# A change to a kernel

A Trainium2 kernel in raw Bass. Each change is traced through the code before it is run; then its result is given, and at the end why.

## The inputs

From the reference program:

~~~python
kernel_name = 'mk_early_fusion_d2_tok_img1024_r4_f9e221'
~~~

The reference program's inputs, by name, type and shape:

~~~text
x: float32 [64, 3, 96, 96]
txt: float32 [64, 32, 256]
L0_tok_W: float32 [256, 768]
L0_tok_b: float32 [256]
L0_tok_cls_token: float32 [1, 1, 256]
L0_tok_pos_embed: float32 [1, 37, 256]
L0_attn_Wk: float32 [256, 256]
L0_attn_bk: float32 [256]
L0_attn_Wq: float32 [256, 256]
L0_attn_bq: float32 [256]
L0_attn_Wv: float32 [256, 256]
L0_attn_bv: float32 [256]
L0_attn_Wp: float32 [256, 256]
L0_attn_bp: float32 [256]
L0_ffn_W1: float32 [1024, 256]
L0_ffn_b1: float32 [1024]
L0_ffn_W2: float32 [256, 1024]
L0_ffn_b2: float32 [256]
L1_attn_B_w: float32 [128, 256]
L1_attn_C_w: float32 [256, 128]
L1_attn_log_A: float32 [128]
L1_attn_D_param: float32 [256]
L1_ffn_router_w: float32 [256, 8]
L1_ffn_w0_kernel: float32 [8, 256, 1368]
L1_ffn_w1_kernel: float32 [8, 256, 1368]
L1_ffn_wo_kernel: float32 [8, 1368, 256]
~~~

## The kernel

This version passes the check below. Parts that the changes do not touch are left out, as marked.

~~~python
from contextlib import ExitStack
import concourse.bass as bass
from concourse import mybir
F32 = mybir.dt.float32
F32R = mybir.dt.float32r
BF16 = mybir.dt.bfloat16
U32 = mybir.dt.uint32
ALU = mybir.AluOpType
ACT = mybir.ActivationFunctionType
AX = mybir.AxisListType.X
P = 128
B = 64
NPATCH = 36
NTXT = 32
L = 1 + NPATCH + NTXT
D = 256
KD = D // P
NTOK = B * L
SEQ = 4
T = SEQ * L
NCH = B // SEQ
TT = 92
TPC = T // TT
NTILE = NTOK // TT
G = 8
TPG = NTILE // G
GSEQ = B // G
PD = 768
KP = PD // P
GP = GSEQ * NPATCH
F = 1024
KF = F // P
NS = 128
E = 8
# ... lines 35 to 37 left out
NH = len(HT)
# ... lines 39 to 47 left out
QEPS = 1e-5
SCALE = float(D) ** -0.5
MASKED = -1e30
ROUND = 12582912.0
# ... lines 52 to 55 left out
def fixed(c):
    return isinstance(c, int)
def fusion_kernel(nc, patches, txt, cls, pos0, pos, tok_b, w_patch, w_k, w_q, w_vT, w_p, b_k, b_q, b_v, b_p,
# ... lines 59 to 61 left out
    with ctx:
        def sem(name):
            return ctx.enter_context(nc.semaphore(name))
        def sbuf(stack, name, shape, dt=F32):
            return stack.enter_context(nc.sbuf_tensor(name, shape, dt))
        xrows = nc.dram_tensor("xrows", (NROW, ROW), F32).ap()
        idt = sbuf(ctx, "idt", [P, P])
        wst = sbuf(ctx, "wst", [P, 2 * KD, H])
        wost = sbuf(ctx, "wost", [P, NH, D])
        pre = ExitStack()
        h = sbuf(pre, "h", [TT, NTILE, D])
        xt = sbuf(pre, "xt", [TT, TPC, D])
        xhi = [sbuf(pre, f"xhi{u}", [P, KD, T], F32R) for u in range(2)]
        xlo = [sbuf(pre, f"xlo{u}", [P, KD, T], F32R) for u in range(2)]
        oT = sbuf(pre, "oT", [P, KD, T])
        st = sbuf(pre, "st", [TT, TPC, 6])
        mv = sbuf(pre, "mv", [TT, TPC, 2])
        ve = sbuf(pre, "ve", [TT, TPC])
        rstd = sbuf(pre, "rstd", [TT, TPC])
# ... lines 81 to 86 stand in the diff
        clo = sbuf(pre, "clo", [P, D], F32R)
        dmat = sbuf(pre, "dmat", [P, KD, P])
        dhi = sbuf(pre, "dhi", [P, KD, P], F32R)
        dlo = sbuf(pre, "dlo", [P, KD, P], F32R)
        at = sbuf(pre, "at", [P, L])
        lat = sbuf(pre, "lat", [P, 1])
        dpt = sbuf(pre, "dpt", [P, KD])
        bkt = sbuf(pre, "bkt", [P, KD])
        bqt = sbuf(pre, "bqt", [P, KD])
        bvt = sbuf(pre, "bvt", [P, KD])
# ... lines 97 to 100 left out
        gsum = sbuf(pre, "gsum", [P, 2])
        gam = sbuf(pre, "gam", [P, 2])
        ginv = sbuf(pre, "ginv", [P, 2])
# ... lines 104 to 106 left out
        upf = sbuf(pre, "upf", [TT, TT])
        up = sbuf(pre, "up", [TT, TT], BF16)
        ones = sbuf(pre, "ones", [TT, TT], BF16)
        tno = sbuf(pre, "tno", [TT, NTILE])
        layers = ExitStack()
        w1st = sbuf(layers, "w1st", [P, KD, F])
        w1q = sbuf(layers, "w1q", [P, KD, F], F32R)
        w2q = sbuf(layers, "w2q", [P, KF, D], F32R)
        khi = sbuf(layers, "khi", [P, KD, D], F32R)
        klo = sbuf(layers, "klo", [P, KD, D], F32R)
        qhi = sbuf(layers, "qhi", [P, KD, D], F32R)
        qlo = sbuf(layers, "qlo", [P, KD, D], F32R)
        vhi = sbuf(layers, "vhi", [P, KD, D], F32R)
        vlo = sbuf(layers, "vlo", [P, KD, D], F32R)
        bvx = sbuf(layers, "bvx", [P, KD, L])
        bvp = sbuf(layers, "bvp", [L, D])
        cosT = sbuf(layers, "cosT", [P, L])
        sinT = sbuf(layers, "sinT", [P, KD, L])
# ... lines 125 to 131 left out
        wplo = sbuf(embed_, "wplo", [P, KP, D], F32R)
        posb = sbuf(embed_, "posb", [P, KD, NPATCH])
        clst = sbuf(embed_, "clst", [P, KD])
        pos0t = sbuf(embed_, "pos0t", [P, KD])
        tokbt = sbuf(embed_, "tokbt", [P, KD])
# ... lines 137 to 143 stand in the diff
        vp = [sbuf(layers, f"vp{u}", [L, SEQ, D]) for u in range(2)]
        wm = sbuf(layers, "wm", [L, T])
        wa = sbuf(layers, "wa", [L, T])
        we = sbuf(layers, "we", [L, T])
        wl = sbuf(layers, "wl", [L, T])
# ... lines 149 to 154 left out
        shi = [sbuf(pre, f"shi{u}", [P, T], F32R) for u in range(2)]
        slo = [sbuf(pre, f"slo{u}", [P, T], F32R) for u in range(2)]
# ... lines 157 to 191 left out
        def psum(name):
            return ctx.enter_context(nc.psum_tensor(name, [P, 1024], F32))
        X, O, S, R = psum("X"), psum("O"), psum("S"), psum("R")
        def banks(t, n, m=P):
            return t[0:m, :].rearrange("p (k n) -> p k n", k=2)[:, :, 0:n]
# ... lines 197 to 206 stand in the diff
        lg_ps lg_taken tno_done rt rt_act rt_pe scattered xz_done
        w_load wo_load w_hi w_lo wo_hi wo_lo row0 row1 row2 gx_ps gx_hi gx_lo meta
        up_ps gl_done hm_done mhi_done mlo_done y_ps y_sb added settled""".split()
        s = {n: sem(n) for n in names}
        patch_loaded, txt_loaded, row_loaded = [s["patch0"], s["patch1"]], [s["txt0"], s["txt1"]], [s["row0"], s["row1"], s["row2"]]
# ... lines 212 to 223 stand in the diff
        def pipeline(e, body, first, end):
            for c in range(first):
                body(c, c % 2, c // 2)
            with e.Fori(first // 2, NCH // 2 - 1) as i:
                body(i * 2, 0, i)
# ... lines 229 to 231 left out
        def live(c, lag):
            return not fixed(c) or 0 <= c - lag < NCH
        def live_group(i, lag):
            return not fixed(i) or 0 <= i - lag < G
        def tiles(a, c, n=TPC):
            return a[:, c * n:(c + 1) * n, :] if fixed(c) else a[:, bass.ds(c * n, n), :]
        N_FIRST, N_LOADED = 6, 24
# ... lines 239 to 243 left out
        k_st, q_st, v_st, p_st = (wst_view(KD * D, KP * D + i * KD * D, KD) for i in range(4))
        c_st = wflat[:, 3584:3584 + D]
        b_st = wst_view(KD * NS, 3840, KD)
        w2_st = oflat[:, 0:KF * D].rearrange("p (k n) -> p k n", k=KF)
# ... lines 248 to 251 left out
        before = S[0:TT, 640:640 + TPG * 2 * E].rearrange("p (t e) -> p t e", e=2 * E)
# ... lines 253 to 256 left out
        def load_expert(sp, e):
# ... lines 258 to 261 left out
            full = NH - 1
# ... lines 263 to 275 left out
        def _(sp):
            for dst, src in ((idt[:], ident), (wst_view(1536, 0, KP), w_patch), (clst[:], cls), (pos0t[:], pos0),
                             (posb[:], pos), (tokbt[:], tok_b)):
                sp.dma_start(dst, src).then_inc(s["first_loaded"], 16)
            for g in range(2):
                sp.dma_start(pst[g][:], patches[g]).then_inc(patch_loaded[g], 16)
                sp.dma_start(tst[g], txt[g]).then_inc(txt_loaded[g], 16)
# ... lines 283 to 287 left out
            ):
                sp.dma_start(dst, src).then_inc(s["loaded"], 16)
            sp.dma_start(rev[:], revno).then_inc(s["loaded"], 16)
            sp.dma_start(upf[:], upper).then_inc(s["loaded"], 16)
            sp.dma_start(tno[:], tokno).then_inc(s["loaded"], 16)
            with sp.Fori(1, G // 2) as i:
                for u in range(2):
                    one = bass.ds(i * 2 + u, 1)
                    sp.wait_ge(s["elo_done"], i * 2 + (u - 1))
                    sp.dma_start(pst[u][:], patches[one].rearrange("a p b n -> (a p) b n")).then_inc(patch_loaded[u], 16)
                    sp.wait_ge(s["e_txt"], i * 2 + (u - 1))
                    sp.dma_start(tst[u], txt[one].rearrange("a p k b n -> (a p) k b n")).then_inc(txt_loaded[u], 16)
            sp.wait_ge(s["zero_ready"], 2)
            sp.dma_start(xrows.rearrange("(p a) n -> p a n", p=P),
# ... lines 302 to 307 stand in the diff
                sp.dma_start(out.rearrange("(t p) n -> p t n", p=TT)[:, bass.ds(c * TPC, TPC), :],
                             tiles(h, c)).then_inc(s["h_out"], 16)
            sp.wait_ge(s["scattered"], 16 * 2 * NTILE)
            sp.wait_ge(s["h_out"], 16 * NCH)
            for j in range(NJ):
                load_rows(sp, 0, j)
            with sp.Fori(0, E - 1) as e:
                sp.wait_ge(s["w_lo"], e * NH + NH)
                sp.wait_ge(s["wo_lo"], e * NH + NH)
                load_expert(sp, e + 1)
                for j in range(NJ):
                    sp.wait_ge(s["gx_ps"], e * NJ + j + 1)
                    sp.wait_ge(s["meta"], e * NJ + j + 1)
                    load_rows(sp, e + 1, j)
            sp.wait_ge(s["h_out"], 16 * NCH)
            sp.wait_ge(s["added"], 16 * ST * NJ * E)
        def ln_stats(dve, n, c):
# ... lines 325 to 330 stand in the diff
                i = nc.vector.bn_aggr(mv[:, t, :], st[:, t, :])
            i.then_inc(s["mv_done"], 1)
# ... lines 333 to 340 stand in the diff
                dve.wait_ge(s["xT_done"], n)
            for t in range(TPC):
                i = nc.vector.tensor_scalar(xt[:, t, :], tiles(h, c)[:, t, :], mv[:, t, 0:1], rstd[:, t:t + 1],
                                            ALU.subtract, ALU.mult)
            i.then_inc(s["xn_done"], 1)
        def ln_transpose(pe, n):
            pe.wait_ge(s["xn_done"], n + 1)
            for t in range(TPC):
                for k in range(KD):
                    i = nc.tensor.transpose(banks(X, T)[:, k, t * TT:(t + 1) * TT], xt[:, t, k * P:(k + 1) * P],
                                            idt[0:TT, 0:TT])
            i.then_inc(s["xT_done"], 1)
        def ln_hi(act, n, u):
            act.wait_ge(s["xT_done"], n + 1)
            nc.scalar.activation(xhi[u][:], banks(X, T), ACT.Copy).then_inc(s["hi_done"], 1)
        def ln_lo(dve, n, u):
            dve.wait_ge(s["hi_done"], n + 1)
            nc.vector.tensor_tensor(xlo[u][:], banks(X, T), xhi[u][:].bitcast(F32), ALU.subtract).then_inc(s["lo_done"], 1)
        def add_back(dve, r, c):
            dve.wait_ge(s["res_tr"], r + 1)
            nc.vector.tensor_tensor(tiles(h, c), tiles(h, c), tok3(X), ALU.add).then_inc(s["res_added"], 1)
        def back_transpose(pe, r, n):
            pe.wait_ge(s["res_sb"], r + 1)
            pe.wait_ge(s["lo_done"], n + 1)
# ... lines 365 to 368 left out
        def mm3(o, ahi, alo, xh, xl, start, stop):
            nc.tensor.matmul(o, ahi, xh, start=start, stop=False)
            nc.tensor.matmul(o, ahi, xl, start=False, stop=False)
            return nc.tensor.matmul(o, alo, xh, start=False, stop=stop)
        @block.tensor
        def _(pe):
# ... lines 375 to 388 left out
            def embed(g, u, first, last):
# ... lines 390 to 412 left out
            nc.tensor.matmul(R[:, 512:514], onesf[:], gsum[:], start=True, stop=True).then_inc(s["set_pe"], 1)
# ... lines 414 to 474 left out
            def ffn(c, u, first, last):
                n = c + NCH
                pe.wait_ge(s["lo_done"], n + 1)
                for f in range(KF):
                    if f >= 4 or not first:
                        pe.wait_ge(s["f_relu"], c * KF + f - 3)
# ... lines 481 to 486 left out
                    if f == 1:
                        pe.wait_ge(s["res_added"], NCH if fixed(c) and c < 2 else NCH + c - 2)
# ... lines 489 to 495 left out
                if last:
                    for f in range(KF):
                        down(c, f)
                        if f == 0:
                            pe.wait_ge(s["res_added"], NCH + c - 1)
# ... lines 501 to 515 stand in the diff
                if not (fixed(c) and c == 0):
                    pe.wait_ge(s["rx_done"], c)
                for t in range(TPC):
                    for k in range(KD):
                        i = nc.tensor.transpose(banks(R, T)[:, k, t * TT:(t + 1) * TT], rxt[:, t, k * P:(k + 1) * P],
# ... lines 521 to 531 left out
            def count_tokens(g):
                pe.wait_ge(s["rt"], g * RT_ALL + RT_CHOICES)
                nc.tensor.matmul(before, up[:], m16[:], start=True, stop=False)
                for t in range(TPG - 1):
                    n = TPG - 1 - t
                    nc.tensor.matmul(before[:, t + 1:, :], ones[:], m16[:, t:t + 1, :].to_broadcast([TT, n, 2 * E]),
                                     start=False, stop=t == TPG - 2)
                for t in range(TPG):
                    i = nc.tensor.matmul(counts, ones[:], m16[:, t, 0:E], start=t == 0, stop=t == TPG - 1)
# ... lines 541 to 546 stand in the diff
                        pe.wait_ge(s["s_scan"], c)
                    for k in range(KD):
                        i = mm3(state_ps, bhi[:, k, :], blo[:, k, :], xhi[u][:, k, :], xlo[u][:, k, :],
# ... lines 550 to 563 stand in the diff
                    back_transpose(pe, 2 * NCH + c - 2, n + 1 if live(c, -1) else 3 * NCH - 1)
                if live(c, 3):
                    router_transpose(c - 3)
                if live(c, 4):
# ... lines 568 to 573 stand in the diff
                if not first:
                    pe.wait_ge(s["gx_lo"], e * NJ + j)
                n = CHUNKS[j][1]
                for t, (a0, a) in enumerate(slot_tiles(n)):
# ... lines 578 to 581 left out
            pe.wait_ge(s["rt"], G * RT_ALL)
            pe.sem_inc(s["y_ps"], 1)
            gx_transpose(0, 0, True)
            def expert(e, last):
                for j, (_, n) in enumerate(CHUNKS):
                    q = e * NJ + j
                    pe.wait_ge(s["gx_lo"], q + 1)
                    for i, (h0, hn) in enumerate(HT):
# ... lines 590 to 592 left out
                        for w in range(2):
                            for k in range(KD):
                                ins = mm3(banks((S, R)[i % 2], n, hn)[:, w, :], whi[:, w * KD + k, h0:h0 + hn],
                                          wlo[:, w * KD + k, h0:h0 + hn], gxhi[j][:, k, 0:n], gxlo[j][:, k, 0:n],
                                          k == 0, k == KD - 1)
                        ins.then_inc(s["up_ps"], 1)
# ... lines 599 to 602 left out
                    for t, (a0, a) in enumerate(slot_tiles(n)):
                        pe.wait_ge(s["y_sb"], q * ST + (ST, ST - 1, ST + 1)[t])
                        o = O[0:a, (t % 2) * 512:(t % 2) * 512 + D]
                        for i, (h0, hn) in enumerate(HT):
# ... lines 607 to 613 left out
                            ins = nc.tensor.matmul(o, ll, wohi[0:hn, i, :], start=False, stop=i == NH - 1)
                        ins.then_inc(s["y_ps"], 1)
# ... lines 616 to 619 left out
        def _(act):
            act.preload_act_table_set("natural_log_exp_and_others")
            act.wait_ge(s["first_loaded"], 16 * N_FIRST)
            nc.scalar.activation(wphi[:], wp_st, ACT.Copy).then_inc(s["wp_hi"], 1)
            def embed_out(g):
                for c, src in enumerate((X, O)):
                    act.wait_ge(s["e_tr"], g * 2 + c + 1)
                    nc.scalar.activation(tiles(h, g * 2 + c), tok3(src), ACT.Copy).then_inc(s["e_h"], 1)
            def embed(g, u, first, last):
                act.wait_ge(patch_loaded[u], (g - u) * 8 + 16 if not fixed(g) else 16 * (g // 2 + 1))
                if not (fixed(g) and g < 2):
                    act.wait_ge(s["e_ps"], g - 1)
                nc.scalar.activation(ehi[u][:], pst[u][:], ACT.Copy).then_inc(s["ehi_done"], 1)
                if not (fixed(g) and g < 2):
                    embed_out(g - 2)
# ... lines 635 to 652 stand in the diff
                if not (fixed(r) and r == 0):
                    act.wait_ge(s["res_tr"], r)
                if bias is None:
                    i = nc.scalar.activation(oT[:], banks(O, T), ACT.Copy)
# ... lines 657 to 660 left out
            def attention(c, u, first, last):
                for z, src, bias, ps_done, z_done, rot in (
                        (zk, S, bkt, s["k_ps"], s["zk_done"], s["kR_done"]), (zq, R, bqt, s["q_ps"], s["zq_done"], s["qR_done"])):
                    act.wait_ge(ps_done, c + 1)
                    if not first:
                        act.wait_ge(rot, c)
                    for m in range(KD):
                        i = nc.scalar.activation(z[:, m, :], banks(src, T)[:, m, :], ACT.Identity, bias=bias[:, m:m + 1])
                    i.then_inc(z_done, 1)
# ... lines 670 to 675 stand in the diff
                nc.scalar.activation(wa[:], wm[:], ACT.Abs).then_inc(s["wa_done"], 1)
                act.wait_ge(s["wa_done"], c + 1)
                nc.scalar.activation(we[:], wa[:], ACT.Exp, scale=-1.0).then_inc(s["we_done"], 1)
                act.wait_ge(s["we_done"], c + 1)
                nc.scalar.activation(wl[:], we[:], ACT.Ln, bias=1.0).then_inc(s["wl_done"], 1)
# ... lines 681 to 683 left out
            def ffn(c, u, first, last):
# ... lines 685 to 687 left out
                for f in range(KF):
                    act.wait_ge(s["f_ps"], c * KF + f + 1)
                    if f >= 4 or not first:
                        act.wait_ge(s["f_split"], c * KF + f - 3)
                    nc.scalar.activation(rf[f % 4][:], quarter[f % 4][:, 0:T], ACT.Relu, bias=b1t[:, f:f + 1])
                    if not first:
                        act.wait_ge(s["f_down"], (c - 1) * KF + f + 1)
                    nc.scalar.activation(hhi[:, f, :], quarter[f % 4][:, 0:T], ACT.Relu,
                                         bias=b1t[:, f:f + 1]).then_inc(s["f_relu"], 1)
                    if f == 1:
                        ln_hi(act, n + 1, 1 - u)
                if last:
                    result(NCH + c - 1, s["f_down"], c * KF, b2t)
                    result(NCH + c, s["f_down"], (c + 1) * KF, b2t)
# ... lines 702 to 714 stand in the diff
                        act.wait_ge(s["lg_ps"], c - 5)
                    nc.scalar.activation(xf[u][:], banks(R, T), ACT.Copy).then_inc(s["rx_done"], 1)
                if live(c, 1):
                    result(2 * NCH + c - 1, s["so_ps"], c, None)
                if u == 0 and live_group(half, ROUTE // 2):
                    g = half - ROUTE // 2
                    act.wait_ge(s["rt"], g * RT_ALL + 2)
                    nc.scalar.activation(r8[1][:], r8[0][:], ACT.Exp).then_inc(s["rt_act"], 1)
                if live(c, 3):
                    act.wait_ge(s["rnb_done"], c - 2)
                    if not (fixed(c) and c == 3):
                        act.wait_ge(s["rxT_done"], c - 3)
                    for dst, done in ((rxt[:], s["rxn_done"]), (tiles(rows, c - 3)[:, :, 0:D], s["rows_done"])):
                        for t in range(TPC):
# ... lines 729 to 734 stand in the diff
                nc.scalar.activation(whi[:, :, h0:h0 + hn], wst[:, :, h0:h0 + hn], ACT.Copy).then_inc(s["w_hi"], 1)
            act.wait_ge(s["scattered"], 16 * 2 * NTILE)
            act.wait_ge(s["h_out"], 16 * NCH)
            act.wait_ge(s["rt"], G * RT_ALL)
# ... lines 739 to 743 left out
            nc.scalar.activation(gxhi[0][:, :, 0:CHUNKS[0][1]], banks(X, CHUNKS[0][1]), ACT.Copy).then_inc(s["gx_hi"], 1)
            def expert(e, last):
                for j, (_, n) in enumerate(CHUNKS):
                    q = e * NJ + j
                    def hidden_hi(i):
                        hn = HT[i][1]
                        act.wait_ge(s["hm_done"], q * NH + i + 1 + NH)
                        nc.scalar.activation(mhi[0:hn, i, 0:n], hm[i % 2][0:hn, 0:n], ACT.Copy).then_inc(s["mhi_done"], 1)
# ... lines 752 to 773 left out
                    for t, (a0, a) in enumerate(slot_tiles(n)):
# ... lines 775 to 777 left out
                        nc.scalar.activation(ys[t][0:a, :], O[0:a, (t % 2) * 512:(t % 2) * 512 + D], ACT.Copy,
                                             scale=gate[j][0:a, t:t + 1]).then_inc(s["y_sb"], 1)
# ... lines 780 to 783 left out
        def _(dve):
            nc.vector.memset(mhalf[:], -0.5).then_inc(s["set_pool"], 1)
            nc.vector.memset(epst[:], EPS).then_inc(s["set_pool"], 1)
            nc.vector.memset(mone[:], -1.0).then_inc(s["set_pool"], 1)
            nc.vector.memset(onesf[:], 1.0).then_inc(s["set_pool"], 1)
            nc.vector.memset(ones[:], 1.0).then_inc(s["set_pool"], 1)
            dve.wait_ge(s["first_loaded"], 16 * N_FIRST)
            nc.vector.tensor_tensor(clst[:], clst[:], pos0t[:], ALU.add).then_inc(s["quant"], 1)
            nc.vector.tensor_tensor(posb[:], posb[:], tokbt[:].unsqueeze(2).to_broadcast([P, KD, NPATCH]),
                                    ALU.add).then_inc(s["quant"], 1)
            dve.wait_ge(s["quant"], 2)
# ... lines 795 to 798 left out
            nc.vector.tensor_tensor(wplo[:], wp_st, wphi[:].bitcast(F32), ALU.subtract).then_inc(s["wp_lo"], 1)
            def embed(g, u, first, last):
                def place_patches(g, u):
# ... lines 802 to 804 left out
                    for k in range(KD):
                        src = (S, R)[u][:, k * 512:k * 512 + GP].rearrange("p (b n) -> p b n", b=GSEQ)
                        i = nc.vector.tensor_tensor(emb[u][:, k, :, 1:1 + NPATCH], src,
                                                    posb[:, k:k + 1, :].to_broadcast([P, GSEQ, NPATCH]), ALU.add)
                    i.then_inc(s["e_emb"], 1)
                dve.wait_ge(s["ehi_done"], g + 1)
                nc.vector.tensor_tensor(elo[u][:], pst[u][:], ehi[u][:].bitcast(F32), ALU.subtract).then_inc(s["elo_done"], 1)
                if not first:
# ... lines 813 to 870 stand in the diff
                if not (fixed(c) and c < 2):
                    dve.wait_ge(s["ao_ps"], c - 1)
                nc.vector.tensor_tensor(vp[u][:], S[0:L, :].rearrange("p (b n) -> p b n", b=SEQ),
                                        bvp[:].unsqueeze(1).to_broadcast([L, SEQ, D]), ALU.add).then_inc(s["v_done"], 1)
                dve.wait_ge(s["w_ps"], c + 1)
                nc.vector.scalar_tensor_tensor(wm[:].rearrange("p (b l) -> p b l", b=SEQ),
                                               R[0:L, 0:T].rearrange("p (b l) -> p b l", b=SEQ), SCALE,
                                               msk[:].unsqueeze(1).to_broadcast([L, SEQ, L]),
                                               ALU.mult, ALU.add).then_inc(s["wm_done"], 1)
                if not first:
# ... lines 881 to 887 stand in the diff
            def ffn(c, u, first, last):
                n = c + NCH
                def split(f):
                    dve.wait_ge(s["f_relu"], c * KF + f + 1)
                    nc.vector.tensor_tensor(hlo[:, f, :], rf[f % 4][:], hhi[:, f, :].bitcast(F32),
                                            ALU.subtract).then_inc(s["f_split"], 1)
# ... lines 894 to 911 left out
            full = [TT, TPG, E]
# ... lines 913 to 916 left out
            def less_max(g):
                k = step(g, 1, V.tensor_reduce(r1[0][:], lg[:], AX, ALU.max))
                step(g, k, V.tensor_tensor(r8[0][:], lg[:], r1[0][:].unsqueeze(2).to_broadcast(full), ALU.subtract))
            def choose(g):
# ... lines 921 to 924 left out
                for choice in range(2):
                    src = r8[0] if choice == 0 else r8[2]
# ... lines 927 to 935 left out
            def take_counts(g):
                dve.wait_ge(s["rt_pe"], g + 1)
                k = step(g, RT_CHOICES + 1, V.tensor_scalar(cnt[:, 0, :], counts, float(CAP), None, ALU.min))
                step(g, k, V.tensor_copy(p16[:], before))
            def place(g):
# ... lines 941 to 953 left out
                k = step(g, k, V.scalar_tensor_tensor(t2[1][:], t2[1][:], BIG, t2[3][:], ALU.subtract, ALU.mult), k - 1)
                k = step(g, k, V.tensor_tensor(tiles(rows, g, TPG)[:, :, D + 1:], q16[:, :, 0:E], q16[:, :, E:], ALU.add), k - 1)
                k = step(g, k, V.tensor_scalar(tiles(slot, g, TPG), t2[1][:], BIG, None, ALU.add))
                assert k == RT_ALL + 1
# ... lines 958 to 963 stand in the diff
                        dve.wait_ge(s["s_lo"], c - 1)
                    for b in range(SEQ):
                        bs = slice(b * L, (b + 1) * L)
                        i = nc.vector.tensor_tensor_scan(hs[u][:, bs], at[:], state_ps[:, bs], 0.0, ALU.mult, ALU.add)
                    i.then_inc(s["s_scan"], 1)
# ... lines 969 to 1005 stand in the diff
            dve.wait_ge(s["scattered"], 16 * 2 * NTILE)
            dve.wait_ge(s["h_out"], 16 * NCH)
            def take_meta(e, j):
                dve.wait_ge(row_loaded[j], e * 32 + 32)
# ... lines 1010 to 1015 left out
            def gx_split(j, q):
                n = CHUNKS[j][1]
                dve.wait_ge(s["gx_hi"], q + 1)
                nc.vector.tensor_tensor(gxlo[j][:, :, 0:n], banks(X, n), gxhi[j][:, :, 0:n].bitcast(F32),
                                        ALU.subtract).then_inc(s["gx_lo"], 1)
            def split_w(e, i):
                h0, hn = HT[i]
                dve.wait_ge(s["w_hi"], e * NH + i + 1)
                nc.vector.tensor_tensor(wlo[:, :, h0:h0 + hn], wst[:, :, h0:h0 + hn],
                                        whi[:, :, h0:h0 + hn].bitcast(F32), ALU.subtract).then_inc(s["w_lo"], 1)
# ... lines 1026 to 1029 left out
            def expert(e, last):
                for j, (_, n) in enumerate(CHUNKS):
# ... lines 1032 to 1037 left out
                    for i, (h0, hn) in enumerate(HT):
# ... lines 1039 to 1044 left out
                        if j == 0:
                            dve.wait_ge(s["wo_hi"], e * NH + i + 1)
                            nc.vector.tensor_tensor(wolo[0:hn, i, :], wost[0:hn, i, :], wohi[0:hn, i, :].bitcast(F32),
                                                    ALU.subtract).then_inc(s["wo_lo"], 1)
# ... lines 1049 to 1061 left out
        def _(pool):
            nc.gpsimd.memset(zrow, 0.0).then_inc(s["zero_ready"], 1)
            pool.wait_ge(s["zero_ready"], 1)
            nc.gpsimd.memset(zrow[:, D:D + 1], BIG).then_inc(s["zero_ready"], 1)
            pool.wait_ge(s["set_pool"], 5)
            def embed(g, u, first, last):
                pool.wait_ge(txt_loaded[u], (g - u) * 8 + 16 if not fixed(g) else 16 * (g // 2 + 1))
                if not (fixed(g) and g < 2):
                    pool.wait_ge(s["e_tr"], g * 2 - 2)
                stand_alone(pool)
                for k in range(KD):
                    i = nc.gpsimd.tensor_copy(emb[u][:, k, :, 1 + NPATCH:], tst[u][:, k])
# ... lines 1074 to 1080 stand in the diff
            def ssm(c, u, half):
                if live_group(half, SCATTER // 2):
                    g = half - SCATTER // 2
                    pool.wait_ge(s["rt"], (g + 1) * RT_ALL)
                    pool.wait_ge(s["rows_done"], g * 2 + 2)
# ... lines 1086 to 1093 left out
                if live(c, 2):
# ... lines 1095 to 1098 left out
                    nc.gpsimd.tensor_tensor(rve[:], rmv[:, :, 1], epst[:], ALU.add).then_inc(s["rve_done"], 1)
                    nc.gpsimd.tensor_tensor(rmn[:], rmv[:, :, 0], mone[:], ALU.mult).then_inc(s["rmn_done"], 1)
# ... lines 1101 to 1104 left out
                    nc.gpsimd.tensor_tensor(rnb[:], rmn[:], rrstd[:], ALU.mult).then_inc(s["rnb_done"], 1)
# ... lines 1106 to 1169 left out
~~~

## The check

Each version is built for the chip and then run in the instruction-level simulator with its race detector on. The run must end, and the outputs must be finite and agree with the reference within bounds. A version can fail by a data race, a semaphore race, a deadlock, NaN or inf, wrong values, a read of memory that it has not written, or a refusal by the build. The simulator fills memory that was never written with NaN and refuses most reads of bytes that still belong to an earlier tile. The race detector takes semaphore waits and drains, with what follows from them, as order. Queue order serves between TensorE's matmuls and transposes, except in the row-tile case below; on another engine it does not order a compute instruction's write after an earlier compute instruction's read, whatever the distance. It also counts as data races, when nothing orders them, two engines on one PSUM bank and 32-partition quadrant, reads included; two matmuls from different row tiles of one tiling mode into one bank and quadrant; and two Pool instructions in which different Q7 cores both read or both write the same 16 partitions, the cores being counted from each operand's start partition. A wait on an engine's compute instruction covers its earlier compute instructions. Most reads of SBUF or PSUM bytes last written under another tensor's name are refused, padding included.

## Change 1, to the kernel above

~~~diff
--- before.py
+++ after.py
@@ -81,6 +81,8 @@
         mhalf = sbuf(pre, "mhalf", [TT, TPC])
         epst = sbuf(pre, "epst", [TT, TPC])
         mone = sbuf(pre, "mone", [TT, TPC])
+        mn = sbuf(pre, "mn", [TT, TPC])
+        nb = sbuf(pre, "nb", [TT, TPC])
         bhi = sbuf(pre, "bhi", [P, KD, NS], F32R)
         blo = sbuf(pre, "blo", [P, KD, NS], F32R)
         chi = sbuf(pre, "chi", [P, D], F32R)
@@ -137,7 +139,7 @@
         embed_.close()
         zk = sbuf(layers, "zk", [P, KD, T])
         zq = sbuf(layers, "zq", [P, KD, T])
-        ra = sbuf(layers, "ra", [P, KD, T])
+        ra = [sbuf(layers, f"ra{i}", [P, KD, T]) for i in range(2)]
         rb = sbuf(layers, "rb", [P, KD, T])
         kR = sbuf(layers, "kR", [P, KD, T])
         qR = sbuf(layers, "qR", [P, KD, T])
@@ -197,10 +199,10 @@
         def tok3(t):
             return t[0:TT, 0:TPC * D].rearrange("p (t n) -> p t n", t=TPC)
         quarter = [S[:, 0:512], S[:, 512:1024], R[:, 0:512], R[:, 512:1024]]
-        names = """first_loaded loaded patch0 patch1 txt0 txt1 set_hi set_gam set_dve set_act set_pe set_pool zero_ready quant passed
+        names = """first_loaded loaded gam_done ginv_done patch0 patch1 txt0 txt1 set_hi set_gam set_dve set_act set_pe set_pool zero_ready quant passed
         wp_hi wp_lo ehi_done elo_done e_ps e_emb e_txt e_tr e_h
-        bn_done mv_done ve_done rstd_done xn_done xT_done hi_done lo_done
-        k_ps q_ps v_ps zk_done zq_done rot_k rot_q kR_done qR_done v_done w_ps wm_done wa_done we_done wl_done
+        bn_done mv_done ve_done mn_done rstd_done nb_done xn_done xT_done hi_done lo_done
+        k_ps q_ps v_ps zk_done zq_done rk_cos rq_cos rot_k rot_q kR_done qR_done v_done w_ps wm_done wa_done we_done wl_done
         wp_done ao_ps f_ps f_relu f_split f_down s_ps s_scan s_hi s_lo so_ps
         res_sb res_tr res_added
         h_out rbn_done rmv_done rve_done rrs_done rmn_done rnb_done rxn_done rows_done rxT_done rx_done
@@ -212,12 +214,14 @@
         block = ctx.enter_context(nc.Block())
         def stand_alone(e):
             e.sem_inc(s["passed"], 1)
-        def chunks(e, body, n):
+        def chunks(e, body, n, before_last=None):
             body(0, 0, True, False)
             body(1, 1, False, False)
             with e.Fori(1, n // 2 - 1) as i:
                 body(i * 2, 0, False, False)
                 body(i * 2 + 1, 1, False, False)
+            if before_last:
+                before_last()
             body(n - 2, 0, False, False)
             body(n - 1, 1, False, True)
         ROUTE, SCATTER, END = 6, 8, NCH + 6
@@ -302,6 +306,8 @@
                          zrow.unsqueeze(1).to_broadcast([P, NROW // P, ROW])).then_inc(s["xz_done"], 16)
             sp.wait_ge(s["xz_done"], 16)
             sp.wait_ge(s["set_dve"], 3)
+            sp.wait_ge(s["set_pe"], 2)
+            sp.wait_ge(s["quant"], 2 + 6 * KF)
             load_expert(sp, 0)
             with sp.Fori(0, NCH) as c:
                 sp.wait_ge(s["res_added"], c + (2 * NCH + 1))
@@ -325,6 +331,8 @@
             for t in range(TPC):
                 i = nc.vector.bn_stats(st[:, t, :], tiles(h, c)[:, t, :])
             i.then_inc(s["bn_done"], 1)
+            if not (fixed(n) and n == 0):
+                dve.wait_ge(s["nb_done"], n)
             dve.wait_ge(s["bn_done"], n + 1)
             stand_alone(dve)
             for t in range(TPC):
@@ -333,8 +341,23 @@
         def ln_rstd(pool, n):
             pool.wait_ge(s["mv_done"], n + 1)
             nc.gpsimd.tensor_tensor(ve[:], mv[:, :, 1], epst[:], ALU.add).then_inc(s["ve_done"], 1)
+            nc.gpsimd.tensor_tensor(mn[:], mv[:, :, 0], mone[:], ALU.mult).then_inc(s["mn_done"], 1)
             pool.wait_ge(s["ve_done"], n + 1)
+            if not (fixed(n) and n == 0):
+                pool.wait_ge(s["xn_done"], n)
             nc.gpsimd.tensor_tensor(rstd[:], ve[:], mhalf[:], ALU.pow).then_inc(s["rstd_done"], 1)
+            pool.wait_ge(s["mn_done"], n + 1)
+            pool.wait_ge(s["rstd_done"], n + 1)
+            nc.gpsimd.tensor_tensor(nb[:], mn[:], rstd[:], ALU.mult).then_inc(s["nb_done"], 1)
+        def ln_norm_act(act, n, c):
+            act.wait_ge(s["nb_done"], n + 1)
+            act.wait_ge(s["xT_done"], n)
+            for t in range(TPC):
+                i = nc.scalar.activation(xt[:, t, :], tiles(h, c)[:, t, :], ACT.Identity,
+                                         scale=rstd[:, t:t + 1], bias=nb[:, t:t + 1])
+            i.then_inc(s["xn_done"], 1)
+        def ahead(c):
+            return c if not fixed(c) or c < NCH else c - NCH
         def ln_norm(dve, n, c):
             dve.wait_ge(s["rstd_done"], n + 1)
             if not (fixed(n) and n == 0):
@@ -501,15 +524,17 @@
                             back_transpose(pe, NCH + c - 1, n + 1)
                     pe.wait_ge(s["res_added"], NCH + c)
                     back_transpose(pe, NCH + c, n + 1)
+            pe.wait_ge(s["quant"], 2 + 6 * KF)
             chunks(pe, ffn, NCH)
-            def ssm_out(c, u):
-                pe.wait_ge(s["s_lo"], c + 1)
+            def skip_term(c, u):
                 pe.wait_ge(s["res_sb"], 2 * NCH + c)
                 for m in range(KD):
+                    mm3(banks(O, T)[:, m, :], dhi[:, m, :], dlo[:, m, :], xhi[u][:, m, :], xlo[u][:, m, :], True, False)
+            def state_term(c, u):
+                pe.wait_ge(s["s_lo"], c + 1)
+                for m in range(KD):
                     ms = slice(m * P, (m + 1) * P)
-                    o = banks(O, T)[:, m, :]
-                    mm3(o, chi[:, ms], clo[:, ms], shi[u][:], slo[u][:], True, False)
-                    i = mm3(o, dhi[:, m, :], dlo[:, m, :], xhi[u][:, m, :], xlo[u][:, m, :], False, True)
+                    i = mm3(banks(O, T)[:, m, :], chi[:, ms], clo[:, ms], shi[u][:], slo[u][:], False, True)
                 i.then_inc(s["so_ps"], 1)
             def router_transpose(c):
                 pe.wait_ge(s["rxn_done"], c + 1)
@@ -541,6 +566,9 @@
                 i.then_inc(s["rt_pe"], 1)
             def ssm(c, u, half):
                 n = c + 2 * NCH
+                if live(c, -1):
+                    pe.wait_ge(s["res_added"], 2 * NCH if fixed(c) and c < 2 else 2 * NCH + c - 2)
+                    ln_transpose(pe, n + 1)
                 if live(c, 0):
                     pe.wait_ge(s["lo_done"], n + 1)
                     if not (fixed(c) and c == 0):
@@ -550,14 +578,11 @@
                                 k == 0, k == KD - 1)
                     i.then_inc(s["s_ps"], 1)
                 if live(c, 1):
-                    ssm_out(c - 1, 1 - u)
+                    state_term(c - 1, 1 - u)
                 if u == 1 and live_group(half, ROUTE // 2):
                     if live(c, 5):
                         pe.wait_ge(s["lg_taken"], c - 4)
                     count_tokens(half - ROUTE // 2)
-                if live(c, -1):
-                    pe.wait_ge(s["res_added"], 2 * NCH if fixed(c) and c < 2 else 2 * NCH + c - 2)
-                    ln_transpose(pe, n + 1)
                 if live(c, 2):
                     if not live(c, -1):
                         pe.wait_ge(s["res_added"], 2 * NCH + c - 2)
@@ -568,6 +593,8 @@
                     if u == 1 and live_group(half, ROUTE // 2):
                         pe.wait_ge(s["rt"], (half - ROUTE // 2) * RT_ALL + RT_TAKEN)
                     logits(c - 4, u)
+                if live(c, 0):
+                    skip_term(c, u)
             pipeline(pe, ssm, ROUTE, END)
             def gx_transpose(e, j, first):
                 pe.wait_ge(row_loaded[j], e * 32 + 32)
@@ -635,18 +662,19 @@
                 if last:
                     embed_out(g - 1)
                     embed_out(g)
-            chunks(act, embed, G)
-            act.wait_ge(s["loaded"], 16 * N_LOADED)
-            act.wait_ge(s["set_dve"], 1)
-            nc.scalar.activation(w1q[:], w1st[:], ACT.Abs, accum_out=gsum[:, 0:1]).then_inc(s["set_gam"], 1)
-            nc.scalar.activation(w2q[:], w2_st, ACT.Abs, accum_out=gsum[:, 1:2]).then_inc(s["set_gam"], 1)
-            for dst, src in ((khi, k_st), (qhi, q_st), (bhi, b_st), (dhi, dmat[:])):
-                nc.scalar.activation(dst[:], src, ACT.Copy)
-            nc.scalar.activation(chi[:], c_st, ACT.Copy)
+            def split_weights():
+                act.wait_ge(s["loaded"], 16 * N_LOADED)
+                act.wait_ge(s["set_dve"], 1)
+                for dst, src in ((khi, k_st), (qhi, q_st), (bhi, b_st), (dhi, dmat[:])):
+                    nc.scalar.activation(dst[:], src, ACT.Copy)
+                nc.scalar.activation(chi[:], c_st, ACT.Copy).then_inc(s["set_hi"], 1)
+                nc.scalar.activation(w1q[:], w1st[:], ACT.Abs, accum_out=gsum[:, 0:1]).then_inc(s["set_gam"], 1)
+                nc.scalar.activation(w2q[:], w2_st, ACT.Abs, accum_out=gsum[:, 1:2]).then_inc(s["set_gam"], 1)
+                nc.scalar.activation(at[:], lat[:].to_broadcast([P, L]), ACT.Exp).then_inc(s["set_act"], 1)
+            chunks(act, embed, G, split_weights)
             act.wait_ge(s["set_pe"], 1)
             nc.scalar.activation(vhi[:], banks(S, D), ACT.Copy)
             nc.scalar.activation(bvp[:], R[0:L, 0:D], ACT.Copy).then_inc(s["set_hi"], 1)
-            nc.scalar.activation(at[:], lat[:].to_broadcast([P, L]), ACT.Exp).then_inc(s["set_act"], 1)
             ln_hi(act, 0, 0)
             def result(r, src_done, count, bias):
                 act.wait_ge(src_done, count)
@@ -670,6 +698,7 @@
                 ln_hi(act, c + 1, 1 - u)
                 if not first:
                     result(c - 1, s["ao_ps"], c, bpt)
+                ln_norm_act(act, c + 2, ahead(c + 2))
                 act.wait_ge(s["wm_done"], c + 1)
                 if not first:
                     act.wait_ge(s["wp_done"], c)
@@ -702,13 +731,13 @@
             chunks(act, ffn, NCH)
             def ssm(c, u, half):
                 n = c + 2 * NCH
+                if live(c, -1):
+                    ln_hi(act, n + 1, 1 - u)
                 if live(c, 0):
                     act.wait_ge(s["s_scan"], c + 1)
                     if not (fixed(c) and c < 2):
                         act.wait_ge(s["so_ps"], c - 1)
                     nc.scalar.activation(shi[u][:], hs[u][:], ACT.Copy).then_inc(s["s_hi"], 1)
-                if live(c, -1):
-                    ln_hi(act, n + 1, 1 - u)
                 if live(c, 4):
                     act.wait_ge(s["rxT_done"], c - 3)
                     if not (fixed(c) and c < 6):
@@ -729,6 +758,8 @@
                             i = nc.scalar.activation(dst[:, t, :], tiles(h, c - 3)[:, t, :], ACT.Identity,
                                                      scale=rrstd[:, t:t + 1], bias=rnb[:, t:t + 1])
                         i.then_inc(done, 1)
+                if live(c, -2):
+                    ln_norm_act(act, n + 2, c + 2)
             pipeline(act, ssm, ROUTE, END)
             def split_w(e, i, a=0):
                 h0, hn = HT[i]
@@ -813,58 +844,46 @@
                     place_patches(g - 1, 1 - u)
                 if last:
                     place_patches(g, u)
-            chunks(dve, embed, G)
-            dve.wait_ge(s["loaded"], 16 * N_LOADED)
-            for m in range(KD):
-                nc.vector.tensor_scalar(dmat[:, m, :], idt[:], dpt[:, m:m + 1], None, ALU.mult)
-            nc.vector.tensor_copy(up[:], upf[:])
-            nc.vector.tensor_copy(bvx[:], bvt[:].unsqueeze(2).to_broadcast([P, KD, L])).then_inc(s["set_dve"], 1)
+            def split_weights():
+                dve.wait_ge(s["loaded"], 16 * N_LOADED)
+                for m in range(KD):
+                    nc.vector.tensor_scalar(dmat[:, m, :], idt[:], dpt[:, m:m + 1], None, ALU.mult)
+                nc.vector.tensor_copy(up[:], upf[:])
+                nc.vector.tensor_copy(bvx[:], bvt[:].unsqueeze(2).to_broadcast([P, KD, L])).then_inc(s["set_dve"], 1)
+                dve.wait_ge(s["set_hi"], 1)
+                for lo, src, hi in ((klo, k_st, khi), (qlo, q_st, qhi), (blo, b_st, bhi), (dlo, dmat[:], dhi), (clo, c_st, chi)):
+                    i = nc.vector.tensor_tensor(lo[:], src, hi[:].bitcast(F32), ALU.subtract)
+                i.then_inc(s["set_dve"], 1)
+            chunks(dve, embed, G, split_weights)
+            dve.wait_ge(s["e_h"], 1)
+            ln_stats(dve, 0, 0)
+            dve.wait_ge(s["set_hi"], 2)
+            nc.vector.tensor_tensor(vlo[:], banks(S, D), vhi[:].bitcast(F32), ALU.subtract).then_inc(s["set_dve"], 1)
             dve.wait_ge(s["set_pe"], 2)
-            nc.vector.tensor_scalar(gam[:], R[:, 512:514], 1.0 / (D * F), QEPS, ALU.mult, ALU.add).then_inc(s["quant"], 1)
-            dve.wait_ge(s["quant"], 3)
-            nc.vector.reciprocal(ginv[:], gam[:]).then_inc(s["quant"], 1)
-            dve.wait_ge(s["quant"], 4)
-            n = 4
-            for i, (w, wq) in enumerate(((w1st[:], w1q), (w2_st, w2q))):
-                nc.vector.tensor_scalar(w, w, ginv[:, i:i + 1], ROUND, ALU.mult, ALU.add).then_inc(s["quant"], 1)
-                dve.wait_ge(s["quant"], n + 1)
-                nc.vector.tensor_scalar(w, w, ROUND, 1.0, ALU.subtract, ALU.min).then_inc(s["quant"], 1)
-                dve.wait_ge(s["quant"], n + 2)
-                ins = nc.vector.tensor_scalar(wq[:], w, -1.0, None, ALU.max)
-                n += 2
-            ins.then_inc(s["set_dve"], 1)
-            dve.wait_ge(s["set_hi"], 1)
-            for lo, src, hi in ((klo, k_st, khi), (qlo, q_st, qhi), (blo, b_st, bhi), (dlo, dmat[:], dhi),
-                                (clo, c_st, chi), (vlo, banks(S, D), vhi)):
-                ins = nc.vector.tensor_tensor(lo[:], src, hi[:].bitcast(F32), ALU.subtract)
-            ins.then_inc(s["set_dve"], 1)
-            dve.wait_ge(s["e_h"], 2 * G)
-            ln_stats(dve, 0, 0)
+            nc.vector.tensor_scalar(gam[:], R[:, 512:514], 1.0 / (D * F), QEPS, ALU.mult, ALU.add).then_inc(s["gam_done"], 1)
+            dve.wait_ge(s["gam_done"], 1)
+            nc.vector.reciprocal(ginv[:], gam[:]).then_inc(s["ginv_done"], 1)
             ln_norm(dve, 0, 0)
             ln_lo(dve, 0, 0)
             ln_stats(dve, 1, 1)
             ln_norm(dve, 1, 1)
-            def ahead(c):
-                return c if not fixed(c) or c < NCH else c - NCH
-            def rotate(c, z, z_done, half_done, dst, dst_done, first):
+            def rotate(c, z, i, z_done, cos_done, half_done, dst, dst_done, first):
                 def seqs(a):
                     return a.rearrange("p k (b l) -> p k b l", b=SEQ)
                 dve.wait_ge(z_done, c + 1)
-                full = [P, KD, SEQ, L]
-                nc.vector.tensor_tensor(seqs(ra[:]), seqs(z[:]),
-                                        cosT[:].unsqueeze(1).unsqueeze(1).to_broadcast(full), ALU.mult)
                 for k in range(KD):
-                    i = nc.vector.tensor_tensor(seqs(rb[:])[:, k], seqs(z[:])[:, 1 - k],
-                                                sinT[:, k:k + 1, :].to_broadcast([P, SEQ, L]), ALU.mult)
-                i.then_inc(half_done, 1)
+                    ins = nc.vector.tensor_tensor(seqs(rb[:])[:, k], seqs(z[:])[:, 1 - k],
+                                                  sinT[:, k:k + 1, :].to_broadcast([P, SEQ, L]), ALU.mult)
+                ins.then_inc(half_done, 1)
                 dve.wait_ge(half_done, c + 1)
+                dve.wait_ge(cos_done, c + 1)
                 if not first:
                     dve.wait_ge(s["w_ps"], c)
-                nc.vector.tensor_tensor(dst[:], ra[:], rb[:], ALU.add).then_inc(dst_done, 1)
+                nc.vector.tensor_tensor(dst[:], ra[i][:], rb[:], ALU.add).then_inc(dst_done, 1)
             def attention(c, u, first, last):
-                rotate(c, zk, s["zk_done"], s["rot_k"], kR, s["kR_done"], first)
+                rotate(c, zk, 0, s["zk_done"], s["rk_cos"], s["rot_k"], kR, s["kR_done"], first)
                 dve.wait_ge(s["kR_done"], c + 1)
-                rotate(c, zq, s["zq_done"], s["rot_q"], qR, s["qR_done"], first)
+                rotate(c, zq, 1, s["zq_done"], s["rq_cos"], s["rot_q"], qR, s["qR_done"], first)
                 ln_lo(dve, c + 1, 1 - u)
                 ln_stats(dve, c + 2, ahead(c + 2))
                 dve.wait_ge(s["v_ps"], c + 1)
@@ -881,7 +900,6 @@
                     add_back(dve, c - 1, c - 1)
                 dve.wait_ge(s["wl_done"], c + 1)
                 nc.vector.scalar_tensor_tensor(wp[u][:], wm[:], 0.0, wl[:], ALU.max, ALU.add).then_inc(s["wp_done"], 1)
-                ln_norm(dve, c + 2, ahead(c + 2))
                 if last:
                     add_back(dve, c, c)
             chunks(dve, attention, NCH)
@@ -958,6 +976,9 @@
             nc.vector.tensor_copy(rows[:, :, D], tno[:]).then_inc(s["tno_done"], 1)
             def ssm(c, u, half):
                 n = c + 2 * NCH
+                g = half - ROUTE // 2
+                if live(c, -1):
+                    ln_lo(dve, n + 1, 1 - u)
                 if live(c, 0):
                     dve.wait_ge(s["s_ps"], c + 1)
                     if not (fixed(c) and c < 2):
@@ -969,37 +990,33 @@
                 if live(c, 5):
                     dve.wait_ge(s["lg_ps"], c - 4)
                     nc.vector.tensor_copy(lg[:, (1 - u) * TPC:(2 - u) * TPC, :], logit_ps).then_inc(s["lg_taken"], 1)
-                if live(c, -1):
-                    ln_lo(dve, n + 1, 1 - u)
-                if live(c, 2):
-                    add_back(dve, 2 * NCH + c - 2, c - 2)
                 if u == 0 and live_group(half, ROUTE // 2):
                     dve.wait_ge(s["lg_taken"], c - 4)
-                    less_max(half - ROUTE // 2)
+                    less_max(g)
+                if live(c, -2):
+                    ln_stats(dve, n + 2, c + 2)
                 if live(c, 0):
                     dve.wait_ge(s["s_hi"], c + 1)
                     nc.vector.tensor_tensor(slo[u][:], hs[u][:], shi[u][:].bitcast(F32), ALU.subtract).then_inc(s["s_lo"], 1)
+                if live(c, 2):
+                    add_back(dve, 2 * NCH + c - 2, c - 2)
                 if u == 1 and live_group(half, ROUTE // 2):
-                    take_counts(half - ROUTE // 2)
-                if live(c, -2):
-                    ln_stats(dve, n + 2, c + 2)
+                    take_counts(g)
                 if live(c, 2):
                     dve.wait_ge(s["res_added"], 2 * NCH + c - 1)
-                    if not (fixed(c) and c == 2):
-                        dve.wait_ge(s["rnb_done"], c - 2)
                     stand_alone(dve)
                     for t in range(TPC):
                         i = nc.vector.bn_stats(rst[:, t, :], tiles(h, c - 2)[:, t, :])
                     i.then_inc(s["rbn_done"], 1)
+                    if not (fixed(c) and c == 2):
+                        dve.wait_ge(s["rnb_done"], c - 2)
                     dve.wait_ge(s["rbn_done"], c - 1)
                     stand_alone(dve)
                     for t in range(TPC):
                         i = nc.vector.bn_aggr(rmv[:, t, :], rst[:, t, :])
                     i.then_inc(s["rmv_done"], 1)
                 if live_group(half, ROUTE // 2):
-                    (choose, place)[u](half - ROUTE // 2)
-                if live(c, -2):
-                    ln_norm(dve, n + 2, c + 2)
+                    (choose, place)[u](g)
             pipeline(dve, ssm, ROUTE + 2, END)
             dve.sem_inc(s["hm_done"], NH)
             dve.sem_inc(s["mlo_done"], 1)
@@ -1074,7 +1091,39 @@
                 i.then_inc(s["e_txt"], 1)
             chunks(pool, embed, G)
             ln_rstd(pool, 0)
-            with pool.Fori(1, 2 * NCH + 2) as n:
+            ln_rstd(pool, 1)
+            def ternary(f):
+                if f == 0:
+                    pool.wait_ge(s["ginv_done"], 1)
+                n = 6 * f
+                blocks = [(w1st[:, :, f * P:(f + 1) * P], w1q[:, :, f * P:(f + 1) * P]), (w2_st[:, f, :], w2q[:, f, :])]
+                for i, (w, _) in enumerate(blocks):
+                    nc.gpsimd.tensor_scalar(w, w, ginv[:, i:i + 1], ROUND, ALU.mult, ALU.add).then_inc(s["quant"], 1)
+                pool.wait_ge(s["quant"], n + 2 + 2)
+                for w, _ in blocks:
+                    nc.gpsimd.tensor_scalar(w, w, ROUND, 1.0, ALU.subtract, ALU.min).then_inc(s["quant"], 1)
+                pool.wait_ge(s["quant"], n + 4 + 2)
+                for w, wq in blocks:
+                    nc.gpsimd.tensor_scalar(wq, w, -1.0, None, ALU.max).then_inc(s["quant"], 1)
+            def cosines(c):
+                for z, i, z_done, dst_done, cos_done in ((zk, 0, s["zk_done"], s["kR_done"], s["rk_cos"]),
+                                                         (zq, 1, s["zq_done"], s["qR_done"], s["rq_cos"])):
+                    pool.wait_ge(z_done, c + 1)
+                    if not (fixed(c) and c == 0):
+                        pool.wait_ge(dst_done, c)
+                    stand_alone(pool)
+                    full = [P, KD, SEQ, L]
+                    nc.gpsimd.tensor_tensor(ra[i][:].rearrange("p k (b l) -> p k b l", b=SEQ),
+                                            z[:].rearrange("p k (b l) -> p k b l", b=SEQ),
+                                            cosT[:].unsqueeze(1).unsqueeze(1).to_broadcast(full), ALU.mult).then_inc(cos_done, 1)
+            for c in range(KF):
+                cosines(c)
+                ln_rstd(pool, c + 2)
+                ternary(c)
+            with pool.Fori(KF, NCH) as c:
+                cosines(c)
+                ln_rstd(pool, c + 2)
+            with pool.Fori(NCH + 2, 2 * NCH + 2) as n:
                 ln_rstd(pool, n)
             pool.wait_ge(s["xz_done"], 16)
             pool.wait_ge(s["tno_done"], 1)
~~~

### Trace

1. Hunks in order.
 - Buffers: `mn`, `nb` added; `ra` becomes two buffers. Semaphores `gam_done ginv_done mn_done nb_done rk_cos rq_cos` added.
 - `chunks` gains `before_last`; SP gains waits on `set_pe` and `quant`.
 - `ln_stats` waits `nb_done`; `ln_rstd` also makes `mn`, `nb`; `ln_norm_act` is new.
 - PE: `quant` wait before FFN; `ssm_out` split into `skip_term` and `state_term`, with the transpose moved first.
 - ACT: weight splits moved into embedding; normalisation in attention and ssm; `ln_hi` moved ahead of `shi`.
 - DVE: weight splits moved, quantisation removed, cosine product removed, ssm reordered, `rnb_done` wait moved.
 - Pool: `ternary`, `cosines`, new `ln_rstd` schedule.

2. Constants: L=69, T=276, TPC=3, NTILE=48, NCH=16, G=8, KF=8. `mn` and `nb` are 12 bytes each per partition, `ra` grows by 2208 bytes; the total cannot be formed because allocations are left out.

3. Statistics. Can `mv` be overwritten early? `ln_stats(n)` waits `nb_done >= n`, and `nb(n-1)` follows the reads of `mv` for `ve` and `mn`. The DVE reader in FFN, `ln_norm(n-1)`, is covered by the own-engine wait on `bn_done >= n+1`. `ve` and `mn` for n are written after `mv_done >= n+1`, hence after `nb(n-1)`. `rstd` and `nb` for n are written after `xn_done >= n`. All four close.

4. `st` lost the old `ln_norm` wait between `bn_aggr` and the next `bn_stats`. In attention, `dve.wait_ge(half_done, c + 1)` is met by a DVE instruction behind the old `bn_aggr`. In ssm, `ln_lo` waits `hi_done`, which follows `xT_done`, `xn_done`, `nb_done` and `mv_done`. Closed.

5. Counts for `ln_rstd`: 0, 1, then c+2 for c=0..7 gives 2..9, the loop 8..15 gives 10..17, then 18..33. The old loop also ended at 33. At n=1 it waits `xn_done >= 1` from DVE; at n=2 it waits 2, from DVE's `ln_norm(dve, 1, 1)`. No cycle.

6. Setup. Can PE overwrite S or R while `place_patches` reads, now that `set_dve` 1 comes before embedding trips 6 and 7? PE's last embedding transposes consume `emb`, so they need `e_emb` 8, whose increment follows the PSUM reads; that PE wait is in left-out lines, yet the transposes need the data in the unchanged code as well. `set_dve` still totals 3, the third being `vlo`, after `set_hi` 2.

7. DVE now waits only `e_h >= 1` before `ln_stats(0)`, which covers chunk 0 of `h`. May PE's transpose 0 overwrite X while ACT is still in `embed_out`? It needs `xn_done` 1, behind DVE's `dve.wait_ge(s["set_hi"], 2)`; that increment is an ACT instruction after all `embed_out`. Chunk 1 is read after the same wait. Closed.

8. `gam` reads R bank 1 after `set_dve` 3 now, so that semaphore no longer holds PE's q projection off R. The projection reads `xlo`, so it needs `lo_done` 1, and `ln_lo(dve, 0, 0)` stands behind `gam` on DVE. No bank conflict follows.

9. Early splits write `khi`, `klo`, `dmat`, `bvx`, `w1q`, `w2q`, all allocated before `embed_`; none share bytes with live embedding tiles. ACT waits `set_dve` 1 and DVE waits `set_hi` 1, in that order of production, so no cycle. `ra` may reuse embedding bytes, but its first write follows `zk_done` 1, which follows PE's projections and all embedding work.

10. `quant`: DVE makes it 2 before Pool can pass `ginv_done`. For f=0 Pool makes 4, waits 4, makes 6, waits 6, makes 8. For f=7, n=42: waits 46 and 48, ends at 50. PE and SP wait 2+48=50. Abs on ACT is ordered before the in-place writes through `set_gam`, PE, `set_pe`, `gam_done`, `ginv_done`. SP's `quant` wait protects `w2_st`, its `set_pe` 2 protects the PE operands in `wst`, and `set_dve` 3 the split reads. Pool operands are SBUF at partition 0 with the same channels, so different Q7 cores do not share partitions. The values -1, 0, 1 are exact in the output dtype.

11. Cosines: Pool writes `ra[0]` after `kR_done >= c`, and DVE reads after `rk_cos >= c+1`. ACT rewrites `zk` after `rot >= c`, which now includes Pool's read. `rb` for q follows the `kR_done` wait; `rb` for the next k follows the `bn_done` wait, which covers the q add. Trips 0, 8 and 15 give the same pairs; the operands have three free dimensions.

12. `ln_norm_act(c+2)` in attention: `nb_done` c+3 needs `ln_stats(c+2)`, and DVE reaches it after the rotations and `ln_lo(c+1)`, none waiting on ACT's later work. `xT_done` c+2 is already met by `ln_hi`. At c=14, `ahead` gives chunk 0; its `add_back` precedes the statistics on DVE. FFN's normalisation stays on DVE, apparently in left-out lines, waiting `xT_done` before rewriting `xt`.

13. ssm transpose first. At c=1, PE waits `res_added` 32 only; can it overwrite X before `ln_lo(33)` has read it? The old `lo_done` wait came first. Now it also waits `xn_done >= 35`: ACT's norm 34 stands behind `ln_hi(33)`, and needs `nb_done` 35, so `mv_done` 35, a DVE instruction behind `ln_lo(33)`. Both reads are covered. At c=6 `res_added` 36 adds `add_back` of chunk 3. At c=14 the same holds with the last chunk, 15.

14. Does the split O group keep its bits? `skip_term(c)` starts each O bank with `start=True`; the next trip runs X transposes, the `state_ps` group, then `state_term(c)` with start False. `state_ps` and `logit_ps` are defined in left-out lines. Logits and counts run before `skip_term` or after `state_term`, so only `state_ps` lies between. The scan for chunk c already runs while ACT and PE use O freely, so sharing a bank with O would already conflict in the old order. On trn2, by the Trainium skill's PSUM page, the bits stay set until a `start` matmul on that bank, so the sum accumulates.

15. `skip_term(c)` waits `res_sb` 32+c: ACT's `result(32+c-1)` in trip c, after `so_ps` c from this trip's `state_term`. At c=0 it waits 32, all FFN results. `xhi[u]` is rewritten after trip c+1's transpose, behind `skip_term` on PE; the skill's TensorE page gives matmuls completing in program order, and `xT_done` carries that to ACT.

16. DVE moved `ln_lo` before the logits copy, so `lo_done` no longer implies `lg_taken`. For u=1 with a live group, `RT_TAKEN` covers the next logits; for u=0, ACT's Exp waits `rt` before `rxn_done`. At c=5 only the left-out body of `logits` can hold the wait. It is not printed, so no fault can be shown.

17. `rst`: `bn_stats` runs before the `rnb_done` wait, but after `res_added >= 2*NCH+c-1`, a DVE increment behind the old `bn_aggr`. `rmv` is still written after `rnb_done`. Trip 7: `less_max`, `s_hi`, `add_back`, `take_counts` need PE work that precedes `logits`; no cycle.

18. No printed line yields a failure. The riskiest access is trip 1's transpose into X, closed by `ln_norm_act`'s `act.wait_ge(s["nb_done"], n + 1)` with the DVE order behind it. Remaining doubt is the unseen `logits` wait at c=5 and space. The forecast is a pass.

Verdict before the run: it passes the check (chance of passing: 77 in 100).

### Result

The version passed the check.

## Why change 1 passed

A near version failed with a data race:

~~~text
RaceCondition: Single-core race (core 0)
WRITE(xhi0) without proper synchronization with prior op READ(xhi0) which is PE instruction #2859, but this WRITE is only synchronized with PE instructions through #2847.
Prior Instruction I-1847 :  PE Matmult out=[dt.float32@O_set:[[1024, 128], [1, 276]]] in=[dt.float32r@xhi0_set:[[552, 128], [1, 276]], dt.float32r@dlo_set:[[256, 128], [1, 128]]] start_tensor_calc=False stop_tensor_calc=True tile_size=(128, 128) tile_position=(0, 0) 
[cut]
~~~

From that version to this one:

~~~diff
--- before.py
+++ after.py
@@ -527,12 +527,13 @@
             pe.wait_ge(s["quant"], 2 + 6 * KF)
             chunks(pe, ffn, NCH)
-            def ssm_out(c, u):
-                pe.wait_ge(s["s_lo"], c + 1)
+            def skip_term(c, u):
                 pe.wait_ge(s["res_sb"], 2 * NCH + c)
                 for m in range(KD):
+                    mm3(banks(O, T)[:, m, :], dhi[:, m, :], dlo[:, m, :], xhi[u][:, m, :], xlo[u][:, m, :], True, False)
+            def state_term(c, u):
+                pe.wait_ge(s["s_lo"], c + 1)
+                for m in range(KD):
                     ms = slice(m * P, (m + 1) * P)
-                    o = banks(O, T)[:, m, :]
-                    mm3(o, chi[:, ms], clo[:, ms], shi[u][:], slo[u][:], True, False)
-                    i = mm3(o, dhi[:, m, :], dlo[:, m, :], xhi[u][:, m, :], xlo[u][:, m, :], False, True)
+                    i = mm3(banks(O, T)[:, m, :], chi[:, ms], clo[:, ms], shi[u][:], slo[u][:], False, True)
                 i.then_inc(s["so_ps"], 1)
             def router_transpose(c):
@@ -578,5 +579,5 @@
                     i.then_inc(s["s_ps"], 1)
                 if live(c, 1):
-                    ssm_out(c - 1, 1 - u)
+                    state_term(c - 1, 1 - u)
                 if u == 1 and live_group(half, ROUTE // 2):
                     if live(c, 5):
@@ -593,4 +594,6 @@
                         pe.wait_ge(s["rt"], (half - ROUTE // 2) * RT_ALL + RT_TAKEN)
                     logits(c - 4, u)
+                if live(c, 0):
+                    skip_term(c, u)
             pipeline(pe, ssm, ROUTE, END)
             def gx_transpose(e, j, first):
~~~

The change puts the transpose of chunk c + 1 (`ln_transpose(pe, n + 1)`) first in each PE `ssm` trip that has one. ACT's `ln_hi(act, n + 1, 1 - u)` waits only for that transpose (`xT_done`) and then overwrites `xhi[1 - u]`.

In the near version, `ssm_out(c - 1, 1 - u)` read that same buffer later in the trip, so `xT_done` did not cover the read. The message fits. The prior read is a PE matmul of `xhi0` with `dlo` and `stop_tensor_calc=True`, the last product of the old `dhi`/`dlo` `mm3`. It is instruction #2859, while the write is synchronized only through #2847. The message does not print the writer; it is likely `ln_hi` in an odd trip, where `1 - u` is 0.

In the passing version `skip_term(c, u)` reads `xhi[u]` at the end of trip c. Trip c+1's transpose stands behind it on PE, so the `xT_done` that releases the rewrite also covers the read. `state_term` reads `chi`, `clo`, `shi` and `slo`, and neither `xhi` nor `xlo`.

The deciding rule comes from the check's text: a wait on an engine's compute instruction covers its earlier compute instructions, not later ones.

The split O group still adds up. `skip_term` starts it with True, `state_term` continues with False, and `has_written` bits persist until another `first_mm` in that bank and quadrant (the Trainium skill's PSUM page).

On a chip. No chip run of this version is shown, and a pass in the simulator leaves that open.

The trace in hindsight. The forecast was right. Step 15 decided it: "`xhi[u]` is rewritten after trip c+1's transpose, behind `skip_term` on PE". The final step ranked the X transpose as riskiest, but the near version broke on `xhi`.

Step 17 is false in "Trip 7: `less_max`": it needs `u == 0` and `half` 3, so it runs in trip 6, and it waits on `lg_taken`, a DVE increment. Trip 7 runs `take_counts` and `place`.

Steps 6, 9, 12, 14 and 16 lean on left-out lines. Step 13 does too: the printed Pool loop ends at `ln_rstd` 33, and chunk 34's must lie in Pool's left-out `ssm` lines. The pass settles for the simulator the open `logits` wait at c=5, the place of `state_ps`, and space.

To carry over. When a transpose moves ahead of other matmuls on PE, list every PE read of the buffer that its semaphore lets another engine overwrite, and check that each stands before the transpose. When an accumulation group is split to achieve this, check that nothing starts a group in its bank and quadrant in between.
